# A change to a kernel

A Trainium2 kernel in raw Bass for eight cores. Each change is traced through the code before it is run; then its result is given, and at the end why.

## The inputs

From the reference program:

~~~python
kernel_name = 'mk_adaln_d1_jaxref_1024_c1c37a'
~~~

The reference program's inputs, by name, type and shape, before any split over the cores:

~~~text
L0_attn_x: float32 [16, 2048, 1024]
L0_attn_W_el: float32 [1024, 24]
L0_attn_b_el: float32 [24]
L0_attn_W_le: float32 [24, 1024]
L0_attn_b_le: float32 [1024]
L0_ffn_W1: float32 [4096, 1024]
L0_ffn_W2: float32 [1024, 4096]
L0_ffn_ln_g: float32 [1024]
L0_ffn_ln_b: float32 [1024]
L0_ffn_router_W: float32 [512, 1024]
L0_ffn_router_b: float32 [512]
L0_ffn_raw_U: float32 [512, 1024]
L0_ffn_raw_V: float32 [512, 1024]
L0_ffn_gamma: float32 [1, 1, 1024]
L0_c: float32 [16, 1024]
L0_wmod: float32 [1024, 6144]
~~~

## The kernel

This version passes the check below. Parts that the changes do not touch are left out, as marked.

~~~python
import numpy as np
import concourse.bass as bass
import concourse.mybir as mybir
from concourse.ap import AP
from concourse.bass_utils import run_bass_kernel_spmd
F32 = mybir.dt.float32
BF16 = mybir.dt.bfloat16
I32 = mybir.dt.int32
AF = mybir.ActivationFunctionType
ALU = mybir.AluOpType
AXX = mybir.AxisListType.X
E = 1024
T = 256
# ... lines 14 to 19 left out
TPB = SEQ // T
NT = BPC * TPB
# ... lines 22 to 49 left out
def build_nc():
# ... lines 51 to 88 left out
    A = nc.alloc_sbuf_tensor
# ... lines 90 to 94 left out
    xs = A("xs", [128, 6, E], F32)
# ... lines 96 to 98 left out
    xnb = A("xnb", [128, 2, E], BF16)
    h1t = A("h1t", [128, 8, 8, 32], BF16)
    uv = A("uv", [128, 8, T], BF16)
    h2k = A("h2k", [128, 2, E], BF16)
    h2t = A("h2t", [128, 2, 8, T], BF16)
    hid = A("hid", [128, 2, 8, T], BF16)
    tmp = A("tmp", [128, E], F32)
    bsb = A("bsb", [128, 256], F32)
    bcg = A("bcg", [128, 4, E], F32)
# ... lines 108 to 122 left out
    i4 = A("i4", [4, 132], F32)
# ... lines 124 to 132 left out
    st6 = A("st6", [128, 2, 2, 6], F32)
# ... lines 134 to 149 left out
    modr = [rowf[p // 2][0:4, E * (p % 2):E * (p % 2 + 1)] for p in range(5)] + [bcg[0:4, 1, :]]
    gambc = h1t.ap().bitcast(F32).rearrange("p a c j -> p (a c j)")
    rbr = hls[0:1, 0, :]
    x00r = tmp[0:1, :]
    h00r = bcg[0:1, 0, :]
    cmpr = bcg.ap().bitcast(BF16)[0:1, 1, 0:1364]
    tabs = bcg[0:32, 2, 0:512]
    dft = bcg[0:32, 3, :]
# ... lines 158 to 161 left out
    cabst = h2k[:, 0, 0:768]
    nnst = h2k[:, 1, 0:896]
    tmpb = tmp.ap().bitcast(BF16)
# ... lines 165 to 167 left out
    psap = ps.ap()
# ... lines 169 to 179 left out
    def tok(t, g):
        b, t0 = t // TPB, (t % TPB) * T + 128 * g
        return b, t0
    def slot(t, g):
        return (2 * (1 - t) + g) if t < 2 else (2 * t + g) % 6
    names = (
        "cst_d c_d ht_d wle_d wel_d x00_d silu wm_d0 wm_d1 wm_d2 wm_d3 wm_d4 wm_d5 wm_used "
        "lnb_d rb_d row_c gate_ga gate_gb rows_d rows_e "
        "sacol_mm sacol_c cst_c cnt_v cnt_ln dvec_c dbc_mm arg_c sin_a frfi_c "
        "a_mm bb_c w_mm ext_c ext_d cabst_d nnst_d nn_mm nn_c cc_mm cc_a cc_v wels_c mw_mm mwt_c mwf_mm mwel_c "
        "wl_c bc_mm bc_c bcga_d bccb_d bcsb_d bcgb_d h2k_mm h2t_c h1_mm h1_c zk_mm zt_c "
        "rw_d ut_d v_d gam_d cnr_mm cnr_c wg_c mean_mm mean_c wgc_c usq_mm gram_mm diag_c un_v un_a ut_c vsq vg_c sub_mm sub_c "
# ... lines 192 to 198 left out
    S = {n: nc.alloc_semaphore(name=n) for n in names}
    def sync_program(sp):
# ... lines 201 to 207 left out
        row_store(sp, 0, 2, "gate_ga", 1, "rows_d")
        row_store(sp, 2, 3, "row_c", 4, "rows_d")
        row_store(sp, 1, 4, "row_c", 5, "rows_d")
# ... lines 211 to 281 left out
        for q in range(4):
            b, t0 = tok(NT - 1, q // 2)
            cols = slice(512 * (q % 2), 512 * (q % 2) + 512)
            sp.wait_ge(S["last_c"], q + 1)
            sp.dma_start(out=oh[b, t0:t0 + 128, cols], in_=xs[:, slot(NT - 1, q // 2), cols]).then_inc(S["last_d"], 16)
# ... lines 287 to 289 left out
    def wmod_load(sp, i):
        if i >= 6:
            sp.wait_ge(S["wm_used"], i - 5)
        sp.dma_start(out=wm_st[i % 6].rearrange("p (j e) -> p j e", j=2),
                     in_=wmodh[i].rearrange("j p e -> p j e")).then_inc(S[f"wm_d{i % 6}"], 16)
    def row_store(sp, kind, piece, ready, count, done):
        sp.wait_ge(S[ready], count)
        sp.dma_start(out=AP(bcs_h, kind * 4 * E, [[E, 4], [1, E]]), in_=modr[piece]).then_inc(S[done], 16)
    def bc_load(eng, b, kind, done):
        slot_of = (0, 3, 2, 1)[kind]
        eng.dma_start(out=bcg[:, slot_of, :],
                      in_=AP(bcs_h, (kind * 4 + 1 + b) * E, [[0, 128], [1, E]])).then_inc(S[done], 16)
# ... lines 302 to 304 left out
    def h1_store(sp, t, g):
# ... lines 306 to 308 left out
        sp.dma_start(out=xt_h[g], in_=xnb[:, g, :]).then_inc(S[f"xst{g}"], 16)
# ... lines 310 to 316 left out
    def h2_store(sp, t, g):
        sp.wait_ge(S["h2_c"], 2 * t + g + 1)
        sp.dma_start(out=ht_h[g], in_=h2k[:, g, :]).then_inc(S[f"hst{g}"], 16)
    def h2_load(sp, t, g):
        sp.wait_ge(S[f"hst{g}"], 16 * (t - 1))
        for b4 in range(4):
            sp.dma_start(out=h2k[32 * b4:32 * (b4 + 1), g, :].rearrange("p (a r) -> p a r", a=4),
# ... lines 324 to 343 left out
        if k < 20:
            sp.wait_ge(S[f"w2s{l % 4}"], 64)
        sp.dma_start(out=w2r[:, k % 4, :, :].rearrange("p a b -> p (a b)"),
                     in_=AP(w2s_h, 256 * E * l, [[2 * E, 128], [1, 2 * E]])).then_inc(S[f"w2_d{k % 4}"], 16)
    def gpsimd_program(pool):
        pool.dma_start(out=welf, in_=welh.rearrange("p c j -> p (c j)")).then_inc(S["wel_d"], 16)
        pool.dma_start(out=wlef, in_=wleh[:]).then_inc(S["wle_d"], 16)
        x_load(pool, 0)
# ... lines 352 to 359 stand in the diff
        w1_load(pool, 0)
        pool.wait_ge(S["sacol_mm"], 1)
        pool.wait_ge(S["dvec_c"], 1)
        pool.dma_start(out=wgc.ap().rearrange("p c j -> p (c j)"), in_=rwh[:]).then_inc(S["rw_d"], 16)
        for q in range(1, 4):
            w1_load(pool, q)
        pool.wait_ge(S["rows_d"], 48)
        pool.wait_ge(S["bc_mm"], 2)
# ... lines 368 to 382 left out
        pool.dma_start(out=vg.ap().rearrange("p k d -> p (k d)"), in_=vh[:]).then_inc(S["v_d"], 16)
        for s in range(10, 16):
            w2_cast_load(pool, s)
        out_store(pool, 1)
        x_load(pool, 3)
        out_store(pool, 0)
        x_load(pool, 4)
        for t in range(3, NT):
# ... lines 391 to 396 stand in the diff
            s = slot(t, g)
            if t >= 3:
                pool.wait_ge(S[f"x_out{s}"], 16 * ((2 * t + g) // 6))
            pool.dma_start(out=xs[:, s, :], in_=xh[b, t0:t0 + 128, :]).then_inc(S[f"x_in{s}"], 16)
    def out_store(pool, t):
        for g in range(2):
            b, t0 = tok(t, g)
            s = slot(t, g)
            pool.wait_ge(S["x3_c"], (2 * (1 - t) if t < 2 else 2 * t) + g + 1)
            pool.dma_start(out=oh[b, t0:t0 + 128, :], in_=xs[:, s, :]).then_inc(S[f"x_out{s}"], 16)
    def w1_load(pool, q):
        if q >= 2:
            pool.wait_ge(S["wm_used"], 17 + q)
# ... lines 410 to 415 left out
    def tensor_program(pe):
        pe_setup(pe)
        pe_pair(pe)
        for t in range(2, NT):
# ... lines 420 to 423 left out
            else:
                if nxt:
                    pe_lat(pe, n)
                pe_w1(pe, t, 0)
                pe_w1(pe, t, 1)
                if nxt:
                    pe_syn(pe, n)
                pe_w1(pe, t, 2)
                pe_w1(pe, t, 3)
                if nxt:
                    pe_ws(pe, n)
                for p in range(4, 8):
                    pe_w1(pe, t, p)
                if nxt:
                    pe_conv(pe, n, 0)
                pe_w2(pe, t, 0)
                if nxt:
                    pe_conv(pe, n, 1)
                for p in range(8, 12):
                    pe_w1(pe, t, p)
                pe_w2(pe, t, 1)
            for p in range(12, 16 if nxt else 14):
                pe_w1(pe, t, p)
            pe_w2(pe, t, 2)
            if not nxt:
                pe_w1(pe, t, 14)
                pe_w1(pe, t, 15)
            if nxt:
                pe_route(pe, n, 0)
                pe_w2(pe, t, 3, (0, 2))
                pe_route(pe, n, 1)
                pe_w2(pe, t, 3, (2, 4))
                pe_dyn(pe, t)
            else:
                pe_last(pe, t)
    def pe_third(pe):
        pe_w1(pe, 2, 0)
# ... lines 461 to 478 stand in the diff
        pe_lat(pe, 1)
        pe_syn(pe, 1)
        pe_prep_router(pe)
        pe_ws(pe, 1)
        pe_h2(pe, 0, 2, 0)
        pe_conv(pe, 1, 0)
        pe_h2(pe, 0, 2, 1)
        pe_pw1(pe, 0, 0)
        pe_conv(pe, 1, 1)
        for p in range(1, 7):
            pe_pw1(pe, 0, p)
        pe_prep_mean(pe)
        pe_pw1(pe, 0, 7)
        pe_h2(pe, 1, 0, 0)
        pe_h2(pe, 1, 0, 1)
        pe_pw1(pe, 1, 0)
        pe_pw1(pe, 1, 1)
        pe_prep_gram(pe)
# ... lines 497 to 507 stand in the diff
        pe_sub(pe, 0, (0, 2))
        pe.wait_ge(S["gate_gb"], 1)
        pe.wait_ge(S["h1_c"], 6)
        pe_bcast(pe, 5, 0)
        pe_sub(pe, 0, (2, 4))
        pe_route(pe, 0, 0)
        pe_route(pe, 0, 1)
        pe_sub(pe, 1, (0, 2))
# ... lines 516 to 523 left out
        pe_syn(pe, 2)
        pe_pw1(pe, 1, 8)
        pe_ws(pe, 2)
        pe_pw1(pe, 0, 9)
        pe_pw1(pe, 1, 9)
        pe_conv(pe, 2, 0)
        pe_pw1(pe, 0, 10)
        pe_pw1(pe, 1, 10)
        pe.wait_ge(S["sub_c"], 8)
# ... lines 533 to 535 left out
        pe_conv(pe, 2, 1)
# ... lines 537 to 569 left out
                               start=(c == 0), stop=(c == 7))
        mm.then_inc(S["w1_mm"], 1)
    def pe_sub(pe, j, part):
        if part[0] == 0 and j:
            pe.wait_ge(S["sub_c"], 4 * j)
        for i in range(*part):
            if j == 0:
                pe.wait_ge(S["gelu"], 12 if i < 2 else 16)
            if j == 2:
# ... lines 579 to 585 stand in the diff
            for k in range(4):
                mm = pe.matmul(bS[tile][g], ztp[tile][:, k, 128 * g:128 * (g + 1)], vg[:, k, 512:1024],
                               start=False, stop=(k == 3))
            mm.then_inc(S["out_mm"], 1)
    def pe_sub_slot(pe, j, i, tiles):
        k, w = 4 * j + i, 2 * (j // 2) + i // 2
        pe.wait_ge(S[f"w2c{k % 4}"], 16 * (k // 4 + 1))
        for c in range(4):
            for tile in tiles:
                for g in range(2):
                    mm = pe.matmul(bS[tile][g], hid_of[tile][w][:, 4 * (i % 2) + c, 128 * g:128 * (g + 1)], w2v[:, k % 4, c, :],
                                   start=(i == 0 and c == 0), stop=(j < 2 and i == 3 and c == 3))
                    if j < 2 and i == 3 and c == 3 and not (tile and g):
                        mm.then_inc(S["sub_mm"], 1)
        if j < 3 or tiles == (0,):
# ... lines 601 to 607 stand in the diff
                                   start=False, stop=(k == 3))
                mm.then_inc(S["sub_mm"], 1)
    def pe_zt(pe, tile, bank):
        pe.wait_ge(S["z_c"], 2 * tile + 2)
        for g in range(2):
            for c in range(4):
                mm = pe.transpose(tpb[bank][:, 4 * g + c, :], zk[:, g, 128 * c:128 * (c + 1)], idb[:])
        mm.then_inc(S["zk_mm"], 1)
    def pe_h1(pe, t, bank):
        for g in range(2):
            pe.wait_ge(S["xn_c"], 2 * t + g + 1)
            if t == 2:
                pe.wait_ge(S["pq_c"], 4)
                pe.wait_ge(S["h2t_c"], 4)
            if t == 3:
                pe.wait_ge(S["clip_c"], 5)
                pe.wait_ge(S["hl_c"], 5)
            for c in range(8):
                mm = pe.transpose(tpb[bank[g] if t == 1 else bank + g][:, c, :], xnb[:, g, 128 * c:128 * (c + 1)], idb[:])
            mm.then_inc(S["h1_mm"], 1)
    def pe_h2(pe, t, bank, g):
        pe.wait_ge(S["bc_c"], 6)
# ... lines 630 to 632 left out
        for c in range(8):
            mm = pe.transpose(tpb[bank + g][:, c, :], (xnb if t else h2k)[:, g, 128 * c:128 * (c + 1)], idb[:])
        mm.then_inc(S["h2k_mm"], 1)
    def pe_setup(pe):
        pe.wait_ge(S["silu"], 1)
        for i in range(8):
            pe_unit(pe, i)
        pe.wait_ge(S["cst_d"], 112)
        pe_h1(pe, 0, 0)
        pe.wait_ge(S["h1_c"], 1)
        pe.wait_ge(S["row_c"], 1)
        pe.wait_ge(S["row_c"], 2)
# ... lines 645 to 655 stand in the diff
        pe.wait_ge(S["bb_c"], 1)
        pe.matmul(psap[0:32, 3, 0:32], tabs[:, 0:32], dft[:, 64:96], start=True, stop=False)
        pe.matmul(psap[0:32, 3, 0:32], tabs[:, 64:96], dft[:, 96:128], start=False, stop=True)
        pe.matmul(psap[0:32, 3, 32:64], tabs[:, 128:160], dft[:, 64:96], start=True, stop=False)
        pe.matmul(psap[0:32, 3, 32:64], tabs[:, 160:192], dft[:, 96:128], start=False, stop=True)
        pe.matmul(psap[0:32, 3, 64:96], tabs[:, 384:416], dft[:, 64:96], start=True, stop=False)
        pe.matmul(psap[0:32, 3, 64:96], tabs[:, 416:448], dft[:, 96:128], start=False, stop=True)
        pe.matmul(psap[0:32, 3, 96:128], tabs[:, 448:480], dft[:, 64:96], start=True, stop=False)
# ... lines 664 to 683 stand in the diff
        pe_unit(pe, 19)
        pe.wait_ge(S["row_c"], 5)
        pe.wait_ge(S["bc_c"], 4)
        pe_bcast(pe, 4, 2)
    def pe_tables(pe):
        pe.wait_ge(S["wels_c"], 1)
        pe.wait_ge(S["h1_c"], 2)
        pe.wait_ge(S["cabst_d"], 16)
# ... lines 692 to 695 left out
                    o, d = 384 * k, m - c + 1
                    pe.matmul(psap[:, 0, 48 * k + 24 * c:48 * k + 24 * (c + 1)], cabst[:, o + 128 * d:o + 128 * (d + 1)],
                              welb[:, 48 * k + 24 * m:48 * k + 24 * (m + 1)],
                              start=(k == 0 and c == 0 and m == 0), stop=False)
        for c in range(4):
            for m in range(4):
                d = m - c + 3
                mm = pe.matmul(psap[:, 0, 96 + 24 * c:120 + 24 * c], nnst[:, 128 * d:128 * (d + 1)],
# ... lines 704 to 710 stand in the diff
        pe.matmul(psap[:, 1, 0:192], jb[:], mwt, start=True, stop=True).then_inc(S["mwf_mm"], 1)
        pe.wait_ge(S["mwel_c"], 1)
        pe.matmul(bA[:, 0:384], jb[:], cabst[:, 0:384], start=True, stop=True)
# ... lines 714 to 721 stand in the diff
            pe.wait_ge(S["row_c"], piece - 1)
        pe.wait_ge(S[f"wm_d{i % 6}"], 16 * (i // 6 + 1))
        for j in range(2):
            for q in range(4):
                mm = pe.matmul(psap[32 * q:32 * q + 4, 4 + 2 * (piece % 2), 0:256], sil[:, 2 * u + j, :],
                               wm_st[i % 6][:, E * j + 256 * q:E * j + 256 * (q + 1)],
                               start=(u == 0 and j == 0), stop=(u == 3 and j == 1))
        mm.then_inc(S["wm_used"], 1)
    def pe_prep_router(pe):
# ... lines 731 to 733 left out
        pe.wait_ge(S["row_c"], 5)
        pe.wait_ge(S["h1_c"], 4)
# ... lines 736 to 754 left out
    def pe_lat(pe, n):
# ... lines 756 to 758 left out
        elif n == 1:
# ... lines 760 to 766 left out
    def pe_syn(pe, n):
        pe.wait_ge(S["bits_c"], n + 1)
        pe.matmul(pFULL, ht_sb[:], corr[:], start=True, stop=True).then_inc(S["syn_mm"], 1)
    def pe_ws(pe, n):
        pe.wait_ge(S["syn_c"], n + 1)
        pe.matmul(pFULL, ones12[:], syn[:], start=True, stop=True).then_inc(S["ws_mm"], 1)
    def pe_conv(pe, n, g):
        tg = slice(128 * g, 128 * (g + 1))
        if g == 0:
            pe.wait_ge(S["corr_c"], n + 1)
            if n >= 2:
                pe.wait_ge(S["hl_c"], 2 * n - 1)
            elif n == 0:
                pe.wait_ge(S["wl_c"], 1)
                pe.wait_ge(S["cc_a"], 1)
        else:
            pe.wait_ge(S["pq_c"], 2 * n + 1)
        for k in range(2):
            for c in range(2):
                pe.matmul(bA[:, 256 * k:256 * (k + 1)], uv[:, 2 * k + c, tg], cab[:, k, 128 * (1 - c):128 * (1 - c) + 256],
                          start=(k == 0 and c == 0), stop=False)
        pe.matmul(bA, corr[:, tg], wlp[:], start=False, stop=True)
        for c in range(4):
            pe.matmul(bB, uv[:, 4 + c, tg], nn[:, 128 * (3 - c):128 * (3 - c) + 512], start=(c == 0), stop=False)
        pe.matmul(bB, corr[:, tg], wlq[:], start=False, stop=True).then_inc(S["conv_mm"], 1)
    def pe_route(pe, n, g):
        tg = slice(128 * g, 128 * (g + 1))
        if n == 0:
# ... lines 795 to 797 left out
            pe.wait_ge(S["bc_c"], 8)
            pe.wait_ge(S["gelu"], 16)
        elif n == 1:
# ... lines 801 to 815 left out
    def pe_w1(pe, t, p):
        if p == 0:
            pe.wait_ge(S["clip_c"], 2 * t + 2)
        elif p == 1:
            pe.wait_ge(S["hl_c"], 2 * t + 2)
        else:
            pe.wait_ge(S["gelu"], 16 * t + p - 1)
        grp = (p // 2 + 2) % 8
        for j in range(2):
            o = 256 * (p % 2) + 128 * j
            for c in range(8):
                mm = pe.matmul(psap[:, 2 + p % 2, T * j:T * (j + 1)], w1t[:, grp, c, o:o + 128], h2t[:, t % 2, c, :],
                               start=(c == 0), stop=(c == 7))
        mm.then_inc(S["w1_mm"], 1)
# ... lines 830 to 860 left out
                    mm = pe.matmul(bout[g][h], zt[:, k, 128 * g:128 * (g + 1)], vg[:, k, 512 * h:512 * (h + 1)],
                                   start=False, stop=(k == 3))
            mm.then_inc(S["out_mm"], 1)
    def vector_program(v):
        v_setup(v)
        v_pair(v)
        for t in range(2, NT):
            n, m = t + 1, t + 2
# ... lines 869 to 876 stand in the diff
                if n < NT:
                    v_bits(v, n)
                v_x3(v, t - 1, 0)
                if n < NT:
                    v_syn(v, n)
                v_x3(v, t - 1, 1)
                if n < NT:
                    v_corr(v, n)
                v_z(v, t)
            if n < NT:
# ... lines 887 to 896 left out
                if m < NT:
                    v_uv(v, m)
                v_top(v, n)
        v_last(v, NT - 1)
    def v_pair(v):
        v.drain()
        for g in range(2):
            for h in range(2):
                v.bn_stats(st6[:, g, h, :], xs[:, slot(0, g), 512 * h:512 * (h + 1)])
        v_bits(v, 1)
        v.drain()
        v_norms(v, 1)
        v_syn(v, 1)
        v.wait_ge(S["bc_c"], 4)
        v.wait_ge(S["bc_c"], 6)
# ... lines 912 to 916 left out
        v.drain()
        v_moments(v, 1, lambda g: xs[:, slot(1, g), :])
        v_h2apply(v, 1, 0)
        v_h2apply(v, 1, 1)
        v_h2stats(v, 0)
        v_h2stats(v, 1)
        v_prep_diag(v)
        v_prep_mean(v)
# ... lines 925 to 937 stand in the diff
        v.drain()
        v_clip(v, 1, 0)
        v_clip(v, 1, 1)
        v_top(v, 1)
        v.drain()
        v_z(v, 1)
        v_bits(v, 2)
        v_sub(v, 1, (0,))
        v_syn(v, 2)
        v_sub(v, 1, (1,))
        v_corr(v, 2)
        v_x2(v, 2, 0)
        v_h2half(v, 2, 0)
        v_x2(v, 2, 1)
# ... lines 952 to 965 stand in the diff
            for g in range(2):
# ... lines 967 to 974 stand in the diff
                    v.wait_ge(S["bc_c"], 8)
                v.drain()
                v.tensor_tensor(u, bS[tile][g], bcg[:, 1, cols], ALU.mult).then_inc(S["sub_c" if j < 3 else "x3m_c"], 1)
                v.drain()
                op = v.tensor_tensor(x, x, u, ALU.add)
                if j == 3:
                    op.then_inc(S["x3_c"], 1)
    def v_h2apply(v, n, g):
# ... lines 983 to 985 left out
        v.scalar_tensor_tensor(tmp[:], xs[:, slot(n, g), :], mv[:, 1, g, 0:1], bcg[:, 2, :], ALU.subtract, ALU.mult)
        v.drain()
        v.scalar_tensor_tensor((xnb if n else h2k)[:, g, :], tmp[:], rst[:, 1, g:g + 1], bcg[:, 3, :],
                               ALU.mult, ALU.add).then_inc(S["h2_c"], 1)
    def v_rsqrt(v, out, var, w, eps):
        ve, hv, sq = w
        v.tensor_scalar(ve, var, eps, None, ALU.add)
        v.drain()
        v.tensor_scalar(out.bitcast(I32), ve.bitcast(I32), -0.5, MAGIC, ALU.mult, ALU.add)
        v.tensor_scalar(hv, ve, -0.5, None, ALU.mult)
        v.drain()
        for _ in range(3):
# ... lines 998 to 1001 left out
            v.scalar_tensor_tensor(out, sq, 1.5, out, ALU.add, ALU.mult)
            v.drain()
    def v_rsqrt1(v, out, var, w, eps):
        ve, hv, sq = w
        v.tensor_scalar(ve, var, eps, None, ALU.add)
        v.drain()
        v.tensor_scalar(out.bitcast(I32), ve.bitcast(I32), -0.5, MAGIC, ALU.mult, ALU.add)
        v.tensor_scalar(hv, ve, -0.5, None, ALU.mult)
        v.drain()
        for _ in range(3):
            v.scalar_tensor_tensor(sq, out, out, hv, ALU.mult, ALU.mult)
            v.drain()
            v.scalar_tensor_tensor(out, sq, 1.5, out, ALU.add, ALU.mult)
            v.drain()
    def v_moments(v, k, src):
        for g in range(2):
            for h in range(2):
                v.bn_stats(st6[:, g, h, :], src(g)[:, 512 * h:512 * (h + 1)])
        v.drain()
        v_norms(v, k)
    def v_norms(v, k):
        v_aggr(v, k)
        v_rstd(v, k)
    def v_aggr(v, k):
        for g in range(2):
            v.bn_aggr(mv[:, k, g, :], st6[:, g, :, :])
# ... lines 1028 to 1033 left out
    def v_xstats(v, t, k):
        for g in range(2):
            v.wait_ge(S[f"x_in{slot(t, g)}"], 16 * ((2 * t + g) // 6 + 1))
        v_moments(v, k, lambda g: xs[:, slot(t, g), :])
    def v_xnorm(v, t, k):
        for g in range(2):
            if t < 4:
# ... lines 1041 to 1044 left out
                v.tensor_scalar(xnb[:, g, :], xs[:, slot(t, g), :], mv[:, k, g, 0:1], rst[:, k, g:g + 1],
                                ALU.subtract, ALU.mult).then_inc(S["xn_c"], 1)
            else:
                nat = tmpb[:, E * g:E * (g + 1)]
                v.tensor_scalar(nat, xs[:, slot(t, g), :], mv[:, k, g, 0:1], rst[:, k, g:g + 1],
# ... lines 1050 to 1055 left out
                v_blocks(v, xnb[:, g, :], nat, 8).then_inc(S["xn_c"], 1)
    def v_blocks(v, out, nat, n):
        return v.transpose(out.rearrange("p (b c j) -> p c b j", b=4, c=n), nat.rearrange("p (c b j) -> p c b j", b=4, c=n))
    def v_uv(v, t):
        b = 1 + t // TPB
        for g in range(2):
            if t < 4:
                v.wait_ge(S["h1_c"], 2 * t + 2)
            else:
                v.wait_ge(S[f"h1t{g}"], 64 * (t - 3))
        if t != 1:
            for c in range(8):
                v.tensor_scalar(h1t[:, :, c, :], h1t[:, :, c, :], sacol[:, 8 + c, b:b + 1], sacol[:, c, b:b + 1],
                                ALU.mult, ALU.add)
            v.drain()
        if t:
            v.wait_ge(S["conv_mm"], 2 * t)
        v.tensor_tensor(uv[:, 4:8, :].rearrange("p c (a j) -> p a c j", a=8), h1t[:, :, 0:4, :], h1t[:, :, 4:8, :], ALU.subtract)
        v.drain()
        v.tensor_tensor(h1t[:, :, 0:4, :], h1t[:, :, 0:4, :], h1t[:, :, 4:8, :], ALU.add)
        v.drain()
        v.tensor_tensor(uv[:, 0:2, :].rearrange("p c (a j) -> p a c j", a=8), h1t[:, :, 0:2, :], h1t[:, :, 2:4, :], ALU.add)
        v.tensor_tensor(uv[:, 2:4, :].rearrange("p c (a j) -> p a c j", a=8), h1t[:, :, 0:2, :], h1t[:, :, 2:4, :],
                        ALU.subtract).then_inc(S["uv_c"], 1)
    def v_bits(v, n):
        v.wait_ge(S["lat_mm"], n + 1)
        v.tensor_scalar(corr[0:24, :], pLAT, belc[:], 0.0, ALU.add, ALU.is_gt).then_inc(S["bits_c"], 1)
# ... lines 1083 to 1090 left out
    def v_x2(v, n, g):
        x = xs[:, slot(n, g), :]
        v.wait_ge(S["q_c"], 2 * n + g + 1)
        v.drain()
        v.tensor_tensor(tmp[:, 0:256], bA[:, 0:256], bsb[:], ALU.add)
        v.tensor_tensor(tmp[:, 256:512], bA[:, 0:256], bsb[:], ALU.subtract)
        v.drain()
        v.tensor_tensor(tmp[:, 512:1024], tmp[:, 0:512], bB, ALU.subtract)
        v.drain()
        v.tensor_tensor(tmp[:, 0:512], tmp[:, 0:512], bB, ALU.add).then_inc(S["pq_c"], 1)
        if n == 0 and g == 0:
            v.wait_ge(S["bc_c"], 2)
# ... lines 1103 to 1105 left out
        v.tensor_tensor(tmp[:], tmp[:], bcg[:, 0, :], ALU.mult)
        v.drain()
        v.tensor_tensor(x, x, tmp[:], ALU.add)
    def v_h2stats(v, n):
        v.drain()
        for g in range(2):
            for h in range(2):
                v.bn_stats(st6[:, g, h, :], (xnb if n else h2k)[:, g, 512 * h:512 * (h + 1)])
        v.drain()
        v_aggr(v, 2 + (n == 1))
    def v_h2half(v, n, g):
        x, nat = xs[:, slot(n, g), :], xnb[:, g, :]
        v.drain()
        for h in range(2):
            v.bn_stats(st6[:, g, h, :], x[:, 512 * h:512 * (h + 1)])
        v.drain()
        v.bn_aggr(mv[:, 1, g, :], st6[:, g, :, :])
# ... lines 1123 to 1131 left out
        v.scalar_tensor_tensor(tmp[:], x, mv[:, 1, g, 0:1], bcg[:, 2, :], ALU.subtract, ALU.mult)
        v.drain()
        v.scalar_tensor_tensor(nat, tmp[:], rst[:, 1, g:g + 1], bcg[:, 3, :], ALU.mult, ALU.add)
# ... lines 1135 to 1139 left out
        v_blocks(v, h2k[:, g, :], nat, 8).then_inc(S["h2_c"], 1)
        for h in range(2):
            v.bn_stats(st6[:, g, h, :], nat[:, 512 * h:512 * (h + 1)])
        v.drain()
    def v_clip(v, n, g):
# ... lines 1145 to 1148 left out
        v.scalar_tensor_tensor(rsb[:, g, :], b0, rst[:, 2 + (n == 1), g:g + 1], cnrb[:], ALU.mult, ALU.add)
        v.drain()
        v.tensor_scalar(rsb[:, g, :], rsb[:, g, :], 10.0, -10.0, ALU.min, ALU.max).then_inc(S["clip_c"], 1)
    def v_top(v, n):
        v.wait_ge(S["alpha"], n + 1)
        for g in range(2):
            v.max(phi[:, g, :], rsb[:, g, :])
        v.drain()
        v.reduce_sum(zc[:, 0, :], phi[:], axis=AXX).then_inc(S["sum_c"], 1)
    def v_z(v, n):
        for g in range(2):
            v.scalar_tensor_tensor(rsb[:, g, :], rsb[:, g, :], phi[:, g, 7:8], rsb[:, g, :], ALU.is_ge, ALU.mult)
        v.tensor_scalar(zc[:, 1, :], zc[:, 0, :], 1e-6, None, ALU.add)
# ... lines 1162 to 1183 left out
    def v_x3(v, t, g):
        x = xs[:, slot(t, g), :]
# ... lines 1186 to 1189 left out
        for h in range(2):
            op = v.tensor_tensor(tmp[:, 512 * h:512 * (h + 1)], bout[g][h], bcg[:, 1, 512 * h:512 * (h + 1)], ALU.mult)
        op.then_inc(S["x3m_c"], 1)
        v.drain()
        v.tensor_tensor(x, x, tmp[:], ALU.add).then_inc(S["x3_c"], 1)
    def v_last(v, t):
        for q in range(4):
            g, cols = q // 2, slice(512 * (q % 2), 512 * (q % 2) + 512)
            x = xs[:, slot(t, g), cols]
            v.wait_ge(S["last_mm"], q + 1)
            v.tensor_tensor(tmp[:, cols], bout[g][q % 2], bcg[:, 1, cols], ALU.mult)
            v.drain()
            v.tensor_tensor(x, x, tmp[:, cols], ALU.add).then_inc(S["last_c"], 1)
    def v_setup(v):
# ... lines 1204 to 1214 left out
        v.drain()
        v.memset(ones12[0:12, 64:76], 1.0)
        v.drain().then_inc(S["cst_c"], 1)
        v_norm1(v, 0)
        v_x00(v)
        v_wel(v)
        v_wle(v)
        v_dvec(v)
# ... lines 1223 to 1241 stand in the diff
        v_uv(v, 1)
    def v_x00(v):
        v.wait_ge(S["x00_d"], 16)
        v.wait_ge(S["cst_d"], 112)
        for h in range(2):
            v.bn_stats(st6[0:1, 0, h, :], x00r[0:1, 512 * h:512 * (h + 1)])
        v.drain()
        v.bn_aggr(d0[0:1, 0:2], st6[0:1, 0, :, :])
# ... lines 1250 to 1252 left out
    def v_wel(v):
        v.wait_ge(S["wel_d"], 16)
        v.tensor_tensor(weld[:, 0:96], welf[:, 0:96], welf[:, 96:192], ALU.add)
        v.tensor_tensor(weld[:, 96:192], welf[:, 0:96], welf[:, 96:192], ALU.subtract)
        v.drain()
        v.tensor_tensor(welb[:, 0:48], weld[:, 0:48], weld[:, 48:96], ALU.add)
        v.tensor_tensor(welb[:, 48:96], weld[:, 0:48], weld[:, 48:96], ALU.subtract)
        v.tensor_copy(welb[:, 96:192], weld[:, 96:192]).then_inc(S["wels_c"], 1)
    def v_dvec(v):
        v.drain()
        v.wait_ge(S["row_c"], 1)
        v.wait_ge(S["row_c"], 2)
        v.tensor_tensor(h00r, x00r, modr[1][0:1, :], ALU.mult)
        v.drain()
        v.tensor_tensor(h00r, h00r, modr[0][0:1, :], ALU.add)
# ... lines 1268 to 1288 left out
        v.tensor_scalar(d0[0:1, 37:38], d0[0:1, 32:33], 0.5, 1.0, ALU.mult, ALU.add)
        v.tensor_scalar(d0[0:1, 33:34], d0[0:1, 32:33], 0.2, 1.0, ALU.mult, ALU.add)
# ... lines 1291 to 1293 left out
        v.tensor_tensor(d0[0:1, 36:37], d0[0:1, 33:34], d0[0:1, 32:33], ALU.mult).then_inc(S["dvec_c"], 1)
    def v_filter(v):
# ... lines 1296 to 1298 left out
        v.tensor_copy(dcol[:], psap[0:32, 1, 0:4])
        v.drain()
        v.tensor_scalar(arg1, ka, dcol[:, 1:2], dcol[:, 0:1], ALU.mult, ALU.add)
        v.tensor_scalar(arg2, ka2, dcol[:, 2:3], dcol[:, 0:1], ALU.mult, ALU.add)
        v.drain()
        v.tensor_tensor(arg2, arg2, ka, ALU.subtract).then_inc(S["arg_c"], 1)
        amp, cs, sn = dft[:, 192:224], dft[:, 224:256], dft[:, 256:288]
        v.wait_ge(S["sin_a"], 1)
# ... lines 1307 to 1318 stand in the diff
        v.tensor_scalar(quar[:, 32:64], w1, 0.25 / E, None, ALU.mult)
        v.drain()
        v.scalar_tensor_tensor(extb[:, 64:96], psap[0:32, 3, 0:32], -0.5 / E, quar[:, 0:32], ALU.mult, ALU.add)
        v.scalar_tensor_tensor(quar[:, 32:64], w3, 0.25 / E, quar[:, 32:64], ALU.mult, ALU.add)
        v.tensor_scalar(quar[:, 0:32], quar[:, 0:32], 0.5, None, ALU.mult)
        v.drain()
        v.scalar_tensor_tensor(quar[:, 64:96], psap[0:32, 3, 0:32], 0.25 / E, quar[:, 0:32], ALU.mult, ALU.add)
# ... lines 1326 to 1331 stand in the diff
        v.wait_ge(S["row_c"], piece + 1)
        v.drain()
        v.scalar_tensor_tensor(t0, g, -1.0, g, ALU.mult, ALU.max)
        v.tensor_scalar(t1, g, 0.0, 2.0, ALU.is_ge, ALU.mult)
        v.drain()
        v.tensor_scalar(t0, t0, 0.25, None, ALU.max)
        v.drain()
        v.scalar_tensor_tensor(g, t1, -1.0, t0, ALU.add, ALU.mult).then_inc(S[done], 1)
        v.drain()
    def v_wle(v):
        v.wait_ge(S["wle_d"], 16)
        t = uv.ap().bitcast(F32).rearrange("p a b -> p (a b)")[0:25, :]
        v.scalar_tensor_tensor(t[:, 0:512], wlef[:, 0:512], 1.0, wlef[:, 512:1024], ALU.mult, ALU.add)
# ... lines 1345 to 1349 left out
        v.tensor_tensor(wlp[0:25, 0:256], t[:, 0:256], t[:, 256:512], ALU.add)
# ... lines 1351 to 1380 left out
    def v_prep_vscale(v):
        v.wait_ge(S["vsq"], 8)
        v.tensor_tensor(pcol[:, 0, 0:4], pcol[:, 0, 0:4], pcol[:, 3, 0:4], ALU.add)
# ... lines 1384 to 1394 left out
    def scalar_program(act):
        a_setup(act)
        a_pair(act)
        for t in range(2, NT):
            n = t + 1
            for p in range(8):
                a_gelu(act, t, p)
                if t == 2 and p == 2:
                    a_h1(act, 3, 0)
            if n < NT and t > 2:
                a_qcopy(act, n, 0)
# ... lines 1406 to 1412 stand in the diff
            a_zt(act, t)
            for p in range(12, 16):
                a_gelu(act, t, p)
            if n < NT:
                a_h2t(act, n, 0)
                a_h2t(act, n, 1)
                a_hlcopy(act, n, 0)
                a_hlcopy(act, n, 1)
                a_route(act, n)
    def a_pair(act):
        a_pgelu(act, 0, 0)
        a_qcopy(act, 1, 1)
        for p in range(1, 5):
            a_pgelu(act, 0, p)
            a_prep_wg(act, 2 * p - 2, 2 * p)
        for p in range(5, 8):
            a_pgelu(act, 0, p)
        act.wait_ge(S["mean_mm"], 1)
        act.activation(hls[:, 1, :], bS[0][0], AF.Copy, scale=1.0 / E).then_inc(S["mean_c"], 1)
        a_h2(act, 1, 0, 0)
# ... lines 1433 to 1443 stand in the diff
        a_hlcopy(act, 0, 1)
        a_route(act, 0)
        a_hlcopy(act, 1, 0)
        a_hlcopy(act, 1, 1)
        a_route(act, 1)
        a_zpair(act, 0, 1)
        for p in (8, 9):
            a_pgelu(act, 0, p)
# ... lines 1452 to 1459 left out
        act.wait_ge(S["sub_c"], 8)
# ... lines 1461 to 1478 left out
    def a_pgelu(act, tile, p):
# ... lines 1480 to 1483 left out
        if tile == 1 and p == 0:
            act.wait_ge(S["rows_d"], 48)
            act.wait_ge(S["bc_mm"], 3)
# ... lines 1487 to 1490 left out
    def a_prep_wg(act, c0, c1):
        act.wait_ge(S["cst_d"], 112)
        for c in range(c0, c1):
            act.activation(wgc[:, c, :], wgc[:, c, :], AF.Copy, scale=lngc[:, c:c + 1]).then_inc(S["wg_c"], 1)
    def a_zpair(act, tile, bank):
        act.wait_ge(S["zk_mm"], tile + 1)
        act.activation(ztp[tile].rearrange("p c (g i) -> p g c i", g=2), tpb[bank].rearrange("p (g c) i -> p g c i", g=2),
                       AF.Copy).then_inc(S["zt_c"], 1)
# ... lines 1499 to 1502 left out
    def a_h1(act, t, bank):
        for g in range(2):
            act.wait_ge(S["h1_mm"], 2 * t + g + 1)
            if t:
                act.wait_ge(S["uv_c"], t)
            act.activation(h1t[:, 4 * g:4 * (g + 1), :, :],
                           tpb[bank[g] if t == 1 else bank + g].rearrange("p c (a j) -> p a c j", a=4), AF.Copy).then_inc(S["h1_c"], 1)
    def a_h1mod(act, t, bank):
        b = 1 + t // TPB
        for g in range(2):
            act.wait_ge(S["h1_mm"], 2 * t + g + 1)
            act.wait_ge(S["uv_c"], t)
            for c in range(8):
                op = act.activation(h1t[:, 4 * g:4 * (g + 1), c, :],
                                    tpb[bank[g]][:, c, :].rearrange("p (a j) -> p a j", a=4), AF.Identity,
                                    bias=sacol[:, c, b:b + 1], scale=sacol[:, 8 + c, b:b + 1])
            op.then_inc(S["h1_c"], 1)
    def a_h2(act, t, bank, g):
        act.wait_ge(S["h2k_mm"], 2 * t + g + 1)
        act.activation(h2t[:, t % 2, :, 128 * g:128 * (g + 1)], tpb[bank + g], AF.Copy).then_inc(S["h2t_c"], 1)
    def a_h2t(act, n, g):
# ... lines 1524 to 1526 left out
        elif g == 0:
            act.wait_ge(S["out_mm"], 2 * n - 2)
        act.wait_ge(S[f"h2t{g}"], 64 * (n - 1))
        act.activation(h2t[:, n % 2, :, 128 * g:128 * (g + 1)].rearrange("p c (a j) -> p a c j", a=4),
                       h2k[:, g, :].rearrange("p (a c j) -> p a c j", a=4, c=8), AF.Copy).then_inc(S["h2t_c"], 1)
    def a_zt(act, t):
        act.wait_ge(S["out_mm"], 2 * t)
        for g in range(2):
            act.wait_ge(S[f"zt{g}"], 64 * (t - 1))
            op = act.activation(zt[:, :, 128 * g:128 * (g + 1)].rearrange("p k (a j) -> p a k j", a=4),
                                zk[:, g, :].rearrange("p (a k j) -> p a k j", a=4, k=4), AF.Copy)
        op.then_inc(S["zt_c"], 1)
    def a_row(act, piece, plus_one):
        act.wait_ge(S["wm_used"], 4 * (piece + 1))
        for q in range(4):
            src = psap[32 * q:32 * q + 4, 4 + 2 * (piece % 2), 0:256]
            dst = modr[piece][:, 256 * q:256 * (q + 1)]
            if plus_one:
                op = act.activation(dst, src, AF.Identity, bias=cst[0:4, 2:3])
# ... lines 1546 to 1555 stand in the diff
        act.dma_start(out=crow[:], in_=rowh[:]).then_inc(S["cst_d"], 16)
        table(act, 18)
        act.wait_ge(S["c_d"], 16)
        act.activation(sil.ap().rearrange("p a b -> p (a b)"), cin.ap().rearrange("p a b -> p (a b)"),
                       AF.Silu).then_inc(S["silu"], 1)
        act.dma_start(out=tabs, in_=tabh[:]).then_inc(S["cst_d"], 16)
        act.dma_start(out=belc[:], in_=belh[:]).then_inc(S["cst_d"], 16)
        act.dma_start(out=jb[:], in_=J_bf_t.ap()[:]).then_inc(S["cst_d"], 16)
        act.dma_start(out=idb[:], in_=I_bf_t.ap()[:]).then_inc(S["cst_d"], 16)
# ... lines 1565 to 1568 left out
        a_row(act, 0, False)
        a_row(act, 1, True)
        a_h1(act, 0, 0)
# ... lines 1572 to 1575 left out
        act.activation(dft[:, 192:224], dft[:, 128:160], AF.Sin, bias=cst[0:32, 0:1], scale=-1.0)
        act.activation(dft[:, 224:256], dft[:, 160:192], AF.Sin, bias=cst[0:32, 1:2], scale=-1.0)
        act.activation(dft[:, 256:288], dft[:, 160:192], AF.Sin).then_inc(S["sin_a"], 1)
        a_row(act, 2, False)
        act.wait_ge(S["ext_c"], 1)
        act.dma_start(out=AP(ext_h, 0, [[32, 32], [E, 3], [1, 32]]),
                      in_=extb.rearrange("p (a b) -> p a b", a=3)).then_inc(S["ext_d"], 16)
        table(act, 10)
        act.wait_ge(S["ext_d"], 16)
# ... lines 1585 to 1600 stand in the diff
        act.wait_ge(S["cnr_mm"], 1)
        act.activation(cnrb[:], bS[0][0], AF.Copy).then_inc(S["cnr_c"], 1)
        a_h2(act, 0, 2, 0)
        a_qcopy(act, 1, 0)
        a_h2(act, 0, 2, 1)
    def a_prep_unorm(act):
        table(act, 6)
        act.wait_ge(S["un_v"], 1)
        act.activation(rsb[:, 0, :], rsb[:, 0, :], AF.Ln)
# ... lines 1610 to 1612 left out
    def a_qcopy(act, n, g):
# ... lines 1614 to 1616 left out
        act.activation(bsb[:], bA[:, 256:512], AF.Copy).then_inc(S["q_c"], 1)
    def a_hlcopy(act, n, g):
# ... lines 1619 to 1623 left out
        act.activation(hls[:, g, :], bB if g == 0 else bD, AF.Copy).then_inc(S["hl_c"], 1)
# ... lines 1625 to 1687 left out
~~~

## The check

Each version is built for the chip and then run in the instruction-level simulator with its race detector on. The run must end, and the outputs must be finite and agree with the reference within bounds. A version can fail by a data race, a semaphore race, a deadlock, NaN or inf, wrong values, a read of memory that it has not written, or a refusal by the build. The simulator fills memory that was never written with NaN and refuses most reads of bytes that still belong to an earlier tile.

## Change 1, to the kernel above

~~~diff
--- before.py
+++ after.py
@@ -352,8 +352,9 @@
         pool.wait_ge(S["cst_c"], 1)
         pool.dma_start(out=ht_sb[0:24, 32:44], in_=hth[:]).then_inc(S["ht_d"], 16)
         pool.dma_start(out=lnbc[:], in_=lnbh[:]).then_inc(S["lnb_d"], 16)
-        pool.wait_ge(S["wm_used"], 9)
+        pool.wait_ge(S["wm_used"], 6)
         x_load(pool, 1)
+        p_gate(pool, 2, "gate_ga")
         pool.wait_ge(S["cabst_d"], 16)
         pool.wait_ge(S["nnst_d"], 16)
         pool.wait_ge(S["wm_d0"], 64)
@@ -391,6 +392,21 @@
             out_store(pool, t - 1)
             if t + 2 < NT:
                 x_load(pool, t + 2)
+    def p_gate(pool, piece, done):
+        g, t0 = modr[piece], tmp[0:4, :]
+        t1 = xnb.ap().bitcast(F32).rearrange("p a b -> p (a b)")[0:4, :]
+        pool.wait_ge(S["dvec_c"], 1)
+        pool.wait_ge(S["h1_c"], 2)
+        pool.wait_ge(S["row_c"], piece + 1)
+        pool.tensor_scalar(t0, g, -1.0, None, ALU.mult)
+        pool.tensor_scalar(t1, g, 0.0, 2.0, ALU.is_ge, ALU.mult)
+        pool.drain()
+        pool.tensor_tensor(t0, t0, g, ALU.max)
+        pool.tensor_scalar(t1, t1, -1.0, None, ALU.add)
+        pool.drain()
+        pool.tensor_scalar(t0, t0, 0.25, None, ALU.max)
+        pool.drain()
+        pool.tensor_tensor(g, t0, t1, ALU.mult).then_inc(S[done], 1)
     def x_load(pool, t):
         for g in range(2):
             b, t0 = tok(t, g)
@@ -461,18 +477,17 @@
         pe_w1(pe, 2, 1)
         pe_w1(pe, 2, 2)
         pe_h1(pe, 3, 0)
-        for p in range(3, 8):
+        for p in range(3, 7):
             pe_w1(pe, 2, p)
         pe_lat(pe, 3)
+        pe_w1(pe, 2, 7)
+        pe_syn(pe, 3)
         pe_w2(pe, 2, 0, (0, 2))
-        pe_syn(pe, 3)
+        pe_ws(pe, 3)
         pe_w2(pe, 2, 0, (2, 4))
-        pe_ws(pe, 3)
-        pe_w1(pe, 2, 8)
-        pe_w1(pe, 2, 9)
         pe_conv(pe, 3, 0)
-        pe_w1(pe, 2, 10)
-        pe_w1(pe, 2, 11)
+        for p in range(8, 12):
+            pe_w1(pe, 2, p)
         pe_conv(pe, 3, 1)
         pe_w2(pe, 2, 1)
     def pe_pair(pe):
@@ -497,11 +512,11 @@
         for p in range(2, 6):
             pe_pw1(pe, 1, p)
         pe_prep_usq(pe)
-        pe_h1(pe, 2, 0)
         for i in range(20, 24):
             pe_unit(pe, i)
         pe_pw1(pe, 1, 6)
         pe_pw1(pe, 1, 7)
+        pe_h1(pe, 2, 0)
         pe.wait_ge(S["un_v"], 1)
         pe.wait_ge(S["mean_c"], 1)
         pe.wait_ge(S["row_c"], 6)
@@ -579,7 +594,7 @@
                 pe.wait_ge(S["gelu"], 24 if i < 2 else 32)
             pe_sub_slot(pe, j, i, (0, 1))
     def pe_sub3(pe, tile):
-        pe.wait_ge(S["sub_c"], 10 + 2 * tile)
+        pe.wait_ge(S["sub_c"], 12 - 2 * tile)
         for i in range(4):
             pe_sub_slot(pe, 3, i, (tile,))
         for g in range(2):
@@ -601,7 +616,7 @@
             mm.then_inc(S["w2_free"], 1)
     def pe_dynh(pe, h):
         pe.wait_ge(S["vg_c"], 4)
-        for tile in range(2):
+        for tile in (1, 0):
             for g in range(2):
                 for k in range(4):
                     mm = pe.matmul(bS[tile][g], ztp[tile][:, k, 128 * g:128 * (g + 1)], vg[:, k, 512 * h:512 * (h + 1)],
@@ -645,11 +660,12 @@
         for k in range(16):
             mm = pe.transpose(psap[:, 0, 4 * k:4 * (k + 1)], modr[k // 8][:, 128 * (k % 8):128 * (k % 8 + 1)], i4[:, 0:4])
         mm.then_inc(S["sacol_mm"], 1)
-        for i in range(8, 12):
+        for i in range(8, 11):
             pe_unit(pe, i)
         pe.wait_ge(S["h1_c"], 2)
         pe.wait_ge(S["dvec_c"], 1)
         pe.matmul(psap[0:32, 1, 0:4], onef[0:1, 0:32], d0[0:1, 36:40], start=True, stop=True).then_inc(S["dbc_mm"], 1)
+        pe_unit(pe, 11)
         pe.wait_ge(S["frfi_c"], 1)
         pe.matmul(psap[0:32, 2, 0:64], dft[:, 0:32], tabs[:, 0:64], start=True, stop=False)
         pe.matmul(psap[0:32, 2, 0:64], dft[:, 32:64], tabs[:, 64:128], start=False, stop=True).then_inc(S["a_mm"], 1)
@@ -664,20 +680,21 @@
         pe.matmul(psap[0:32, 3, 96:128], tabs[:, 480:512], dft[:, 96:128], start=False, stop=True).then_inc(S["w_mm"], 1)
         for i in range(12, 15):
             pe_unit(pe, i)
-        pe.wait_ge(S["gate_ga"], 1)
-        pe_bcast(pe, 2, 2)
         pe.wait_ge(S["sacol_c"], 1)
         pe_tables(pe)
         pe_lat(pe, 0)
+        pe.wait_ge(S["gate_ga"], 1)
+        pe_bchalf(pe, 2, 5, 0)
         pe_syn(pe, 0)
+        pe_bchalf(pe, 2, 7, 1).then_inc(S["bc_mm"], 1)
+        pe_ws(pe, 0)
+        pe_conv(pe, 0, 0)
+        pe.wait_ge(S["bc_c"], 2)
+        pe_h1(pe, 1, (5, 7))
         pe_unit(pe, 15)
-        pe_ws(pe, 0)
-        pe_unit(pe, 16)
-        pe_conv(pe, 0, 0)
-        pe_h1(pe, 1, (5, 7))
-        pe_unit(pe, 17)
         pe_conv(pe, 0, 1)
-        pe_unit(pe, 18)
+        for i in range(16, 19):
+            pe_unit(pe, i)
         pe.wait_ge(S["row_c"], 4)
         pe.wait_ge(S["nn_c"], 2)
         pe_bcast(pe, 3, 2)
@@ -704,7 +721,6 @@
                                welb[:, 96 + 24 * m:120 + 24 * m], start=False, stop=(c == 3 and m == 3))
         mm.then_inc(S["mw_mm"], 1)
         pe.wait_ge(S["ext_c"], 1)
-        pe.wait_ge(S["bc_c"], 2)
         pe.matmul(bC, jb[:], nnst[:, 0:512], start=True, stop=True)
         pe.matmul(bD[:, 0:384], jb[:], nnst[:, 512:896], start=True, stop=True).then_inc(S["nn_mm"], 1)
         pe.wait_ge(S["mwt_c"], 1)
@@ -714,8 +730,10 @@
         pe.matmul(bB[:, 0:384], jb[:], cabst[:, 384:768], start=True, stop=True).then_inc(S["cc_mm"], 1)
         pe.wait_ge(S["nn_c"], 2)
     def pe_bcast(pe, piece, bank):
-        pe.matmul(psap[:, bank, :], i4[:, 4:132], modr[piece][:, 0:512], start=True, stop=True)
-        pe.matmul(psap[:, bank + 1, :], i4[:, 4:132], modr[piece][:, 512:1024], start=True, stop=True).then_inc(S["bc_mm"], 1)
+        pe_bchalf(pe, piece, bank, 0)
+        pe_bchalf(pe, piece, bank + 1, 1).then_inc(S["bc_mm"], 1)
+    def pe_bchalf(pe, piece, bank, h):
+        return pe.matmul(psap[:, bank, :], i4[:, 4:132], modr[piece][:, 512 * h:512 * (h + 1)], start=True, stop=True)
     def pe_unit(pe, i):
         piece, u = i // 4, i % 4
         if u == 0 and piece >= 2:
@@ -869,8 +887,8 @@
             if t == 2:
                 v.drain()
                 v_uv(v, n)
+                v_bits(v, n)
                 v_z(v, t)
-                v_bits(v, n)
                 v_syn(v, n)
                 v_corr(v, n)
             else:
@@ -925,13 +943,13 @@
         v_prep_unorm(v)
         v_norm1(v, 2)
         v_gate(v, 5, "gate_gb")
-        v_uv(v, 2)
         v_prep_scale(v)
         v_rstd(v, 2)
         v_rstd(v, 3)
         v_sub(v, 0, (0, 1))
         v_clip(v, 0, 0)
         v_clip(v, 0, 1)
+        v_uv(v, 2)
         v_top(v, 0)
         v.drain()
         v_z(v, 0)
@@ -952,14 +970,14 @@
         v_h2half(v, 2, 1)
         v_aggr(v, 2)
         v_prep_vscale(v)
+        v_sub(v, 2, (1, 0))
         v_rstd(v, 2)
-        v_sub(v, 2, (0, 1))
         v_sub(v, 3, (1,))
         v_clip(v, 2, 0)
         v_clip(v, 2, 1)
+        v_top(v, 2)
         v_norm1(v, 3)
         v_sub(v, 3, (0,))
-        v_top(v, 2)
     def v_sub(v, j, tiles):
         cols = slice(512 * (j % 2), 512 * (j % 2) + 512)
         for tile in tiles:
@@ -967,8 +985,10 @@
                 x, u = xs[:, slot(tile, g), cols], tmp[:, 512 * g:512 * (g + 1)]
                 if j < 2 and tile and g:
                     v.wait_ge(S["w2_free"], 4 * j + 4)
-                elif j < 3:
+                elif j < 2:
                     v.wait_ge(S["sub_mm"], 3 * j + 2 * tile + g + 1)
+                elif j == 2:
+                    v.wait_ge(S["sub_mm"], 6 + 2 * (1 - tile) + g + 1)
                 else:
                     v.wait_ge(S["out_mm"], 2 * (1 - tile) + g + 1)
                 if j == 0 and tile == 0 and g == 0:
@@ -1223,19 +1243,14 @@
         v.wait_ge(S["sacol_mm"], 1)
         v.tensor_copy(sacol.ap().rearrange("p a b -> p (a b)"), psap[:, 0, 0:64]).then_inc(S["sacol_c"], 1)
         v_filter(v)
-        v_gate(v, 2, "gate_ga")
         v_uv(v, 0)
-        for g in range(2):
-            v.wait_ge(S[f"x_in{slot(1, g)}"], 16)
-        for g in range(2):
-            for h in range(2):
-                v.bn_stats(st6[:, g, h, :], xs[:, slot(1, g), 512 * h:512 * (h + 1)])
+        v.drain()
+        v_norms(v, 3)
         v_tables(v)
-        v.drain()
-        v_norms(v, 3)
         v_bits(v, 0)
         v_syn(v, 0)
         v_corr(v, 0)
+        v.wait_ge(S["gate_ga"], 1)
         v_xnorm(v, 1, 3)
         v_x2(v, 0, 0)
         v_x2(v, 0, 1)
@@ -1307,12 +1322,14 @@
         v.tensor_tensor(dft[:, 0:32], amp, cs, ALU.mult)
         v.tensor_tensor(dft[:, 32:64], amp, sn, ALU.mult).then_inc(S["frfi_c"], 1)
         m1, m2 = dft[:, 288:352], dft[:, 352:416]
+        v_half_stats(v, 1, 0)
         v.wait_ge(S["a_mm"], 1)
         v.tensor_tensor(m1, psap[0:32, 2, 0:64], tabs[:, 192:256], ALU.mult)
         v.tensor_tensor(m2, psap[0:32, 2, 0:64], tabs[:, 256:320], ALU.mult)
         v.drain()
         v.tensor_tensor(dft[:, 64:96], m1[:, 0:32], m1[:, 32:64], ALU.subtract)
         v.tensor_tensor(dft[:, 96:128], m2[:, 0:32], m2[:, 32:64], ALU.add).then_inc(S["bb_c"], 1)
+        v_half_stats(v, 1, 1)
         quar, w1, w3 = dft[:, 416:512], psap[0:32, 3, 64:96], psap[0:32, 3, 96:128]
         v.wait_ge(S["w_mm"], 1)
         v.tensor_scalar(quar[:, 0:32], psap[0:32, 3, 32:64], 0.5 / E, None, ALU.mult)
@@ -1326,6 +1343,10 @@
         v.drain()
         v.tensor_tensor(extb[:, 0:32], quar[:, 32:64], quar[:, 64:96], ALU.add)
         v.tensor_tensor(extb[:, 32:64], quar[:, 32:64], quar[:, 64:96], ALU.subtract).then_inc(S["ext_c"], 1)
+    def v_half_stats(v, t, g):
+        v.wait_ge(S[f"x_in{slot(t, g)}"], 16)
+        for h in range(2):
+            v.bn_stats(st6[:, g, h, :], xs[:, slot(t, g), 512 * h:512 * (h + 1)])
     def v_gate(v, piece, done):
         g, t0 = modr[piece], tmp[0:4, :]
         t1 = xnb.ap().bitcast(F32).rearrange("p a b -> p (a b)")[0:4, :]
@@ -1406,7 +1427,7 @@
                 a_qcopy(act, n, 1)
             for p in range(8, 12):
                 a_gelu(act, t, p)
-                if t == 2 and p == 9:
+                if t == 2 and p == 8:
                     a_qcopy(act, n, 0)
             if t == 2:
                 a_qcopy(act, n, 1)
@@ -1433,11 +1454,11 @@
         a_h2(act, 1, 0, 1)
         for p in range(6):
             a_pgelu(act, 1, p)
-        a_h1(act, 2, 0)
         a_prep_unorm(act)
         a_row(act, 5, False)
         a_pgelu(act, 1, 6)
         a_pgelu(act, 1, 7)
+        a_h1(act, 2, 0)
         act.wait_ge(S["rows_e"], 16)
         a_bcast(act, 4, 0, 1)
         a_hlcopy(act, 0, 0)
@@ -1546,10 +1567,10 @@
             else:
                 op = act.activation(dst, src, AF.Copy)
         op.then_inc(S["row_c"], 1)
-    def a_bcast(act, n, bank, dst):
+    def a_bcast(act, n, bank, dst, step=1):
         act.wait_ge(S["bc_mm"], n)
         for h in range(2):
-            act.activation(bcg[:, dst, 512 * h:512 * (h + 1)], psap[:, bank + h, :], AF.Copy).then_inc(S["bc_c"], 1)
+            act.activation(bcg[:, dst, 512 * h:512 * (h + 1)], psap[:, bank + step * h, :], AF.Copy).then_inc(S["bc_c"], 1)
     def a_setup(act):
         act.dma_start(out=x00r, in_=x00h[:]).then_inc(S["x00_d"], 16)
         act.dma_start(out=i4[:], in_=I4_t.ap()[:]).then_inc(S["cst_d"], 16)
@@ -1585,16 +1606,16 @@
         act.dma_start(out=cabst.rearrange("p (a b) -> p a b", a=2),
                       in_=AP(ext_h, 1, [[1, 128], [E, 2], [1, 384]])).then_inc(S["cabst_d"], 16)
         act.dma_start(out=nnst, in_=AP(ext_h, 2 * E + 1, [[1, 128], [1, 896]])).then_inc(S["nnst_d"], 16)
-        a_bcast(act, 1, 2, 0)
         act.wait_ge(S["nn_mm"], 1)
         act.activation(nn[:, 512:896], bD[:, 0:384], AF.Copy).then_inc(S["nn_c"], 1)
         act.wait_ge(S["cc_mm"], 1)
         act.activation(cab[:, 1, :], bB[:, 0:384], AF.Copy).then_inc(S["cc_a"], 1)
-        a_row(act, 3, True)
+        a_bcast(act, 1, 5, 0, 2)
         a_qcopy(act, 0, 0)
         act.wait_ge(S["sacol_c"], 1)
         a_h1mod(act, 1, (5, 7))
         a_qcopy(act, 0, 1)
+        a_row(act, 3, True)
         a_bcast(act, 2, 2, 2)
         a_row(act, 4, False)
         a_bcast(act, 3, 2, 3)
~~~

### Trace

1. Hunks in order.
- Pool: wait on `wm_used` drops from 9 to 6. New `p_gate(2)` uses modr[2], tmp[0:4], xnb[0:4] and increments `gate_ga`.
- - `pe_third`: w1 and w2 of tile 2 and lat, syn, ws and conv of tile 3 are reordered (banks 2/3, bA/bB, bout).
- `pe_pair`: `pe_h1(pe, 2, 0)` moves behind units 20-23 and pw1(1,6), pw1(1,7).
- `pe_sub3`, `pe_dynh`, `v_sub`: the tile order of the dynamic and j=2 passes is swapped (`sub_c`, `sub_mm`, `out_mm`).
- `pe_setup`: unit 11 moves. The gate broadcast moves to banks 5 and 7 behind the tables, and units 15-18 move.
- `pe_tables` loses the wait `bc_c` 2. `pe_bcast` is split into halves.
- Vector loop: bits before z at t=2. Vector pair: `v_uv(v, 2)` goes behind the clips, and sub 2 and top 2 move.
- `v_setup`, `v_filter`: `v_gate(2)` is removed, the stats of tile 1 are split in halves, and the norms go before the tables.
- Act: `a_qcopy` at p==8, `a_h1(act, 2, 0)` behind `a_row(5)` and pgelu(1,6), (1,7). `a_bcast` gains a step, and `a_row(3)` moves.

2. Is `p_gate` legal, and are its values right? All operands are SBUF fp32 on partitions 0-3. That is one Q7 core's share, and drains separate the dependent steps. t0 = max(max(-g,g),0.25) and t1 = 2*(g>=0)-1, the same formula as `v_gate`. t1 is written before the second drain and read after the third. Legal and equal in value.

3. Are its scratch bytes free? tmp[0:1] is x00r, read in `v_dvec`, and `dvec_c` 1 is incremented at that function's end. xnb is read by `pe_h1(0)`, and the Act copies after it bring `h1_c` to 2. The next printed vector writers are `v_xnorm(v, 1, 3)` and `v_x2(v, 0, 0)`, both behind `v.wait_ge(S["gate_ga"], 1)`. Most of `v_tables` is left out, so whether it touches tmp is not visible.

4. Can the setup deadlock? Pool needs `row_c` 3, so `wm_used` 12, so unit 11. Unit 11 follows dbc_mm, which needs `dvec_c` 1 and `h1_c` 2. `v_half_stats(v, 1, 0)` needs x_in0, and `x_load(pool, 1)` is issued before `p_gate`, behind only 6 units. No cycle there. After the tables PE waits for `gate_ga`, then issues banks 5 and 7 around syn(0) and conv(0,0), then waits `bc_c` 2. Act reaches `a_bcast(act, 1, 5, 0, 2)` after `cc_a`, which does not need that wait. Conv(0,1) needs `pq_c` 1, so q_c 1 from `a_qcopy(0,0)`, which follows the bcast. `a_row(3)` needs `wm_used` 16, and unit 15 precedes conv(0,1). Units 16-18 need `row_c` 3. PE then needs `row_c` 4 from `a_row(3)`. The chain is acyclic.

5. PSUM banks in setup: do bcast halves in 5 and 7 meet anything? Units use `4 + 2 * (piece % 2)`, so 4 and 6. `pe_h1(pe, 1, (5, 7))` follows `pe.wait_ge(S["bc_c"], 2)`, which Act's reads of both halves produce. The wait removed before `bC` guarded the old broadcast in banks 2/3, and that broadcast no longer precedes it. `ext_c` covers the vector reads of bank 3.

6. Swapped sub order at j=2: slots 0 and 1 give `sub_mm` 3 each, since `not (tile and g)` skips one of four, so 6 in total. For j=2, tile 1 comes first under `for tile in (1, 0)`. Vector waits 6 + 2*(1-tile)+g+1: tile 1 gives 7, 8 and tile 0 gives 9, 10. `sub_c` is 8 before j=2, tile 1's two drains give 10 and tile 0's give 12. `pe_sub3` waits 12-2*tile: tile 1 waits 10, tile 0 waits 12. The counts match.

7. Moved `pe_h1(pe, 2, 0)` and `a_h1(act, 2, 0)`: what did their old places order? The source is xnb. For t<4 `v_xnorm` writes `xnb[:, g, :]` directly and increments `xn_c`. The vector order is `v_prep_unorm(v)`, `v_norm1(v, 2)`, `v_gate(v, 5, "gate_gb")`. The body of `v_norm1` is not printed, but PE's t=2 transpose waits `xn_c` 5 and 6, which only the norm of tile 2 can supply here.

`v_gate` takes `t1 = xnb.ap().bitcast(F32)...[0:4, :]` as scratch. That is 1024 fp32 per partition, all 4096 bytes of both halves of xnb on partitions 0-3. Does any line hold it until PE has read xnb? Its only wait is `v.wait_ge(S["row_c"], piece + 1)`, which is `row_c` 6.

8. Before the change `a_row(act, 5, False)` stood behind `a_h1(act, 2, 0)` on Act, and `a_h1` waits `h1_mm` 5 and 6. So `row_c` 6 implied that both transpose groups had completed. After the change Act runs `a_prep_unorm`, `a_row(5)`, pgelu(1,6), pgelu(1,7), then `a_h1(2)`. `a_row(5)` waits only `wm_used` 24.

On PE, units 20-23 now come before pw1(1,6), pw1(1,7) and `pe_h1(2)`. So `wm_used` 24, hence `row_c` 6, can be reached with no transpose of tile 2 issued.

9. Does another path order it? `v_uv(v, 2)`, which waits `h1_c` 6, used to follow `v_gate` and now follows later still. Neither place protects `v_gate`. `un_v` and `un_a` concern the norms, which finish before. The transpose waits `xn_c` 5/6, `pq_c` 4 and `h2t_c` 4, none of which comes from `v_gate`. PE waits for `gate_gb` only after `pe_sub(pe, 0, (0, 2))`.

Thus the vector write of t1 into xnb[0:4] and PE's read of xnb[0:4] are unordered. PE still has sixteen-row-block matmul groups for pw1(1,6) and (1,7) to run, so the overwrite probably even lands first. Tokens 0-3 of each half would then carry +-1 or bf16 fragments of them. `p_gate` guards the same scratch with `h1_c` 2, but nothing guards this one.

10. Remaining places. Act's order around `a_row(5)` makes no deadlock: its units precede the pw1 calls. `pe_bcast(pe, 5, 0)` waits `h1_c` 6 before overwriting banks 0 and 1. `v_uv(2)` behind the clips needs nothing from `pe_lat(2)`, and route(0) does not need `uv_c` 3. In the tail, `v_norm1(3)` after `v_top(2)` moves no printed wait.

11. Weighing: setup and the swapped subs close on the printed waits. The tile-2 xnb scratch conflict exists on every schedule as a missing order, and a race detector should report it before any output is compared. The forecast is a data race on xnb between `v_gate(v, 5, ...)` and `pe_h1(pe, 2, 0)`.

Verdict before the run: it fails with a data race (chance of passing: 5 in 100).

### Result

The version was refused by the build.

~~~text
AssertionError: tensor_tensor on nc.gpsimd: max with in0 dt.float32, in1 dt.float32 and out dt.float32 has no Pool-engine datapath: with a floating-point out the Pool engine runs only pow, or add, subtract and mult on floating-point inputs (neuron-cc: NCC_IBIR766 "the Pool engine only supports pow/add/subtract/mult for float TensorTensor", or NCC_IXCG966 / NCC_IXCG083 when in0 is a 32- or 64-bit integer); use nc.vector.tensor_tensor
  line 1697, in kernel: nc = build_nc()
  line 1663, in build_nc: gpsimd_program(nc.gpsimd)
  line 357, in gpsimd_program: p_gate(pool, 2, "gate_ga")
  line 404, in p_gate: pool.tensor_tensor(t0, t0, g, ALU.max)
~~~

## Trying a fix

The message refuses `pool.tensor_tensor(t0, t0, g, ALU.max)` in `p_gate`, called with piece 2: float max of two tensors has no Pool datapath, while add, subtract and mult do. The change caused this by moving the gate from Vector to Pool. A repair has to give |g| with permitted operations. The sign `t1` is 1 or -1, so `g * t1` is exactly |g|; `t1` must be finished first. This keeps the gate on Pool. A second fault, which steps 7 to 9 found, is mended too: `v_gate(v, 5, "gate_gb")` writes scratch over `xnb` without waiting for the tile 2 transposes. They bring `h1_mm` to 6, two per tile. Waiting for that count before the gate keeps the moved transposes where the change put them.

~~~diff
--- before.py
+++ after.py
@@ -399,9 +399,9 @@
         pool.wait_ge(S["h1_c"], 2)
         pool.wait_ge(S["row_c"], piece + 1)
-        pool.tensor_scalar(t0, g, -1.0, None, ALU.mult)
         pool.tensor_scalar(t1, g, 0.0, 2.0, ALU.is_ge, ALU.mult)
         pool.drain()
-        pool.tensor_tensor(t0, t0, g, ALU.max)
         pool.tensor_scalar(t1, t1, -1.0, None, ALU.add)
+        pool.drain()
+        pool.tensor_tensor(t0, g, t1, ALU.mult)
         pool.drain()
         pool.tensor_scalar(t0, t0, 0.25, None, ALU.max)
@@ -943,4 +943,5 @@
         v_prep_unorm(v)
         v_norm1(v, 2)
+        v.wait_ge(S["h1_mm"], 6)
         v_gate(v, 5, "gate_gb")
         v_prep_scale(v)
~~~

Both tensor-tensor operations in `p_gate` are now float mult, and each dependent step follows a drain, so the build should get past them. The new wait orders PE's reads of `xnb` before the scratch write. The printed producers of `h1_mm` 6 need nothing after the gate on Vector, so no cycle is seen. Left-out bodies such as `v_tables` and the many reordered passes could still hide a race or deadlock; the pass is somewhat likelier than not. Chance of passing: 66 in 100.

The patched version passed the check.

The run confirms that the build accepts the mult form and that the whole version passes, though not on a chip. The patch cures the refusal and keeps the gate on Pool. The `h1_mm` wait closes the `xnb` order by the code, but no run tested it alone. It gives up overlap of the whole gate with `pe_pw1(pe, 1, 6)` and `pe_pw1(pe, 1, 7)`; scratch outside `xnb` could keep that overlap. That `v_tables` leaves the scratch alone is not visible.

## Why change 1 failed

The rule that decides the case stands in the build's message: with a floating-point output, a Pool `tensor_tensor` runs only pow, or add, subtract and mult on floating-point inputs. Before the change the vector engine took the absolute value, in one `scalar_tensor_tensor` with mult and max, so the rule did not apply. The `ALU.max` that stays on Pool is in a `tensor_scalar`, which the patched version builds.

The second fault falls under another rule: scratch laid over a live buffer needs its last reader ordered before the write.

On a chip. The build refuses this version, so no program exists and nothing reaches a chip.

The trace in hindsight. Step 2 went wrong. It declared `p_gate` "Legal and equal in value" from the operands being SBUF fp32 on partitions 0-3, without checking each ALU op against the Pool engine. The formula was equal; the legality was assumed.

Step 4 misplaces a broadcast half, without effect on its conclusion: both halves are issued before `pe_conv(pe, 0, 0)`, and only `pe_syn(pe, 0)` stands between them.

Steps 7 to 9 found a missing order on `xnb`. The build ended before any run could show it, and no version was run with that order missing and the build fault gone, so the finding rests on the code. Step 11 ranked that race first, though a build refusal comes before any run.

Step 9's "sixteen-row-block matmul groups" cannot be counted from the code: the loops of `pe_pw1` are not printed. Step 9 is also wrong that the overwritten tokens would carry +-1 or fragments of them: `v.tensor_scalar(t1, g, 0.0, 2.0, ALU.is_ge, ALU.mult)` leaves 0 or 2 in `t1`, and the -1 is added only in the instruction that writes `g`.

Step 10's "moves no printed wait" is false too: `v_top(v, 2)` carries `v.wait_ge(S["alpha"], n + 1)`, which now stands before `v_norm1(v, 3)` and `v_sub(v, 3, (0,))`. The patched version keeps that order and passes.

To carry over. When elementwise work is moved to the Pool queue, check each instruction's ALU op together with its dtypes against what that engine runs, because a float `tensor_tensor` with max is refused there.
